# A change to a kernel

A Trainium2 kernel in raw Bass. Each change is traced through the code before it is run; then its result is given, and at the end why.

## The inputs

From the reference program:

~~~python
kernel_name = 'mk_vit_tower_d1_tok_img768_r4_f0a727'
~~~

The reference program's inputs, by name, type and shape:

~~~text
x: float32 [64, 3, 224, 224]
L0_tok_W_lin: float32 [192, 768]
L0_tok_b_lin: float32 [192]
L0_tok_cls_token: float32 [1, 192]
L0_attn_qkv_weight: float32 [576, 192]
L0_attn_proj_weight: float32 [192, 192]
L0_ffn_gate_weight: float32 [8, 192]
L0_ffn_gate_bias: float32 [8]
L0_ffn_w1: float32 [8, 128, 192]
L0_ffn_w2: float32 [8, 192, 128]
L0_ffn_w3: float32 [8, 128, 192]
L0_ffn_sw1: float32 [128, 192]
L0_ffn_sw2: float32 [192, 128]
L0_ffn_sw3: float32 [128, 192]
~~~

## The kernel

This version passes the check below. Parts that the changes do not touch are left out, as marked.

~~~python
from contextlib import ExitStack
import concourse.bass as bass
from concourse import mybir
F32 = mybir.dt.float32
F16 = mybir.dt.float16
ACT = mybir.ActivationFunctionType
ALU = mybir.AluOpType
AX = mybir.AxisListType
IMAGES = 64
CHANNELS, SIDE, GRID = 3, 224, 14
PS = SIDE // GRID
PATCHES = GRID * GRID
TOKENS = PATCHES + 1
PCHUNKS = CHANNELS * PS * PS // 128
TR = 99
SLOTS = 2 * TR
KEYS = (TR - 1, TR)
C = 192
KC = C // 2
HEADS, D = 12, 16
PAIRS = HEADS // 2
QUAD = 4
QUADS = HEADS // QUAD
QB = 32
VB = 32
EXPERTS, INTER = 8, 128
NE = EXPERTS + 1
EGROUPS = 4
TOTAL = IMAGES * TOKENS
LANES = 4
GT = 128 * LANES
FULL = TOTAL // GT
REST = (TOTAL - FULL * GT) // LANES
SX = 64.0
SW = 256.0
SS = SX * SW
# ... lines 37 to 41 left out
HB = 8
def reached(value):
    return not isinstance(value, int) or value > 0
def settle(eng, settled):
    eng.sem_inc(settled, 1)
class Index:
    def __init__(self, i, c, unroll=UNROLL, limit=IMAGES):
        self.i, self.c, self.unroll, self.limit = i, c, unroll, limit
    def back(self, d):
        return Index(self.i, self.c - d, self.unroll, self.limit)
# ... lines 52 to 54 left out
    def active(self):
        return not self.known or 0 <= self.unroll * self.i + self.c < self.limit
    def times(self, per, plus=0):
        return self.i * (self.unroll * per) + (self.c * per + plus)
    def halves(self, per, plus=0):
        return self.i * (self.unroll // 2 * per) + (self.c // 2 * per + plus)
    def quarters(self, per, plus=0):
        return self.i * (self.unroll // 4 * per) + (self.c // 4 * per + plus)
    def mod(self, m):
        return self.c % m
def vit_layer(nc, xp, w_lin, bias_cls, w_qkv, w_proj, w_gate, gate_bias, w13, w2,
              ident, before4, before8, out):
    hidden_dram = nc.dram_tensor("hidden_dram", [IMAGES, TOKENS, C], F32).ap()
    with ExitStack() as ctx:
        def sb(name, shape, dt=F32):
            return ctx.enter_context(nc.sbuf_tensor(name, shape, dt))
        def sem(name):
            return ctx.enter_context(nc.semaphore(name))
        with ExitStack():
            def stage(name, shape):
                return sb(name, shape)
            def split_pair(name, shape):
# ... lines 77 to 84 stand in the diff
            gbias = sb("gbias", [128, LANES, EXPERTS])
            bef4 = sb("bef4", [128, EGROUPS, EGROUPS])
            bef8 = sb("bef8", [128, EXPERTS, EXPERTS])
            eps = sb("eps", [128, 1])
            minus_half = sb("minus_half", [128, LANES])
            eps_qk = sb("eps_qk", [128, 1])
# ... lines 91 to 103 stand in the diff
            stats = sb("stats", [TR, 2, 6])
            meanvar = sb("meanvar", [TR, 2, 2])
            h_rstd = sb("h_rstd", [TR, 2])
            h_lnvar = sb("h_lnvar", [TR, 2])
            xnorm = sb("xnorm", [TR, 2, C])
            xT_hi = sb("xT_hi", [KC, 2, SLOTS], F16)
            xT_lo = sb("xT_lo", [KC, 2, SLOTS], F16)
            qk_sq = sb("qk_sq", [TR, 2 * HEADS, D])
            qk_var = sb("qk_var", [TR, 2 * HEADS])
            qk_lnvar = sb("qk_lnvar", [TR, 2 * HEADS])
            qk_rstd = sb("qk_rstd", [TR, 2 * HEADS])
            qk_norm = [sb(f"qk_norm{t}", [TR, 2 * HEADS, QB]) for t in range(2)]
            qT = [sb(f"qT{p}", [128, QUADS, SLOTS]) for p in range(2)]
            kT = [sb(f"kT{p}", [128, QUADS, SLOTS]) for p in range(2)]
            v = [sb(f"v{p}", [TR, 2, HEADS, VB]) for p in range(2)]
            prob = [sb(f"prob{q}", [TR, QUAD, 2, SLOTS]) for q in range(QUADS)]
            oT = [sb(f"oT{p}", [128, QUADS, SLOTS]) for p in range(2)]
            o_rden = sb("o_rden", [TR, 2, HEADS])
            o_norm = sb("o_norm", [TR, 2, C])
            onT_hi = sb("onT_hi", [KC, 2, SLOTS], F16)
            onT_lo = sb("onT_lo", [KC, 2, SLOTS], F16)
            h2 = [sb(f"h2{p}", [TR, 2, C]) for p in range(2)]
            w_loaded = [sem(f"w_loaded{n}") for n in range(len(weights))]
            consts_loaded = sem("consts_loaded")
# ... lines 128 to 133 stand in the diff
                @block.sync
                def _(sp):
                    for n, (f, _, _, dram) in enumerate(weights):
                        sp.dma_start(f[:], dram).then_inc(w_loaded[n], 16)
                    for tile, dram in others:
                        sp.dma_start(tile[:], dram).then_inc(consts_loaded, 16)
                    sp.wait_ge(consts_loaded, 16 * len(others))
                @block.scalar
                def _(act):
                    for n, (f, hi, _, _) in enumerate(weights):
                        act.wait_ge(w_loaded[n], 16)
                        if n == 0:
                            act.wait_ge(w_centred, 3)
                        act.activation(hi[:], f[:], ACT.Copy, scale=SW).then_inc(w_hi_done, 1)
                @block.vector
                def _(dve):
                    dve.wait_ge(w_loaded[0], 16)
                    for k in range(2):
                        qk = qkv_f[:, k, 0:2 * C].rearrange("p (h d) -> p h d", d=D)
                        dve.tensor_reduce(qk_mean[:, k, :], qk, AX.X, ALU.add).then_inc(w_centred, 1)
                    dve.wait_ge(w_centred, 2)
                    dve.tensor_scalar(qk_mean[:], qk_mean[:], 1.0 / D, None, ALU.mult).then_inc(w_lo_done, 1)
                    dve.wait_ge(w_lo_done, 1)
                    for k in range(2):
                        qk = qkv_f[:, k, 0:2 * C].rearrange("p (h d) -> p h d", d=D)
                        mean = qk_mean[:, k, :].unsqueeze(2).broadcast_to([KC, 2 * HEADS, D])
                        last = dve.tensor_tensor(qk, qk, mean, ALU.subtract)
# ... lines 161 to 168 stand in the diff
                    pool.memset(minus_half[:], -0.5)
                    pool.memset(eps_qk[:], (SS / SQ) ** 2 * EPS)
                    for t in range(2):
                        pool.memset(qk_norm[t][:], 0.0)
                    for p in range(2):
                        pool.memset(v[p][:], 0.0).then_inc(v_zeroed, 1)
                    pool.wait_ge(v_zeroed, 2)
                    for p in range(2):
                        last = pool.memset(v[p][:].rearrange("p t h e -> p (t h) e")[:, :, D:D + 1], 1.0)
                    last.then_inc(consts_set, 1)
                    pool.wait_ge(consts_set, 1)
        phase_a(nc, xp, hidden_dram, sem, locals())
        phase_b(nc, hidden_dram, out, sem, sb, locals())
def phase_a(nc, xp, hidden_dram, sem, bufs):
    (lin_f, qkv_hi, qkv_lo, proj_hi, proj_lo, id32, biascls, eps, eps_qk, xin,
     h, stats, meanvar, h_rstd, h_lnvar, xnorm, xT_hi, xT_lo, qk_sq, qk_var, qk_lnvar, qk_rstd,
     qk_norm, qT, kT, v, prob, oT, o_rden, o_norm, onT_hi, onT_lo, h2) = (
        bufs[n] for n in (
            "lin_f qkv_hi qkv_lo proj_hi proj_lo id32 biascls eps eps_qk xin "
            "h stats meanvar h_rstd h_lnvar xnorm xT_hi xT_lo qk_sq qk_var qk_lnvar qk_rstd "
            "qk_norm qT kT v prob oT o_rden o_norm onT_hi onT_lo h2").split())
    with ExitStack() as ctx:
# ... lines 191 to 197 left out
        hid = ps_hid[0:TR, 0:2 * C].rearrange("p (t c) -> p t c", t=2)
        x_feat = ps_qk[0:KC, 0:2 * SLOTS].rearrange("p (k s) -> p k s", k=2)
        qk_ps = ps_qk[0:TR, 0:2 * C].rearrange("p (h d) -> p h d", d=D)
        qkT_ps = ps_mix[:, 0:QUADS * TR].rearrange("p (b s) -> p b s", s=TR)
        o_feat = ps_mix[0:KC, 0:2 * SLOTS].rearrange("p (k s) -> p k s", k=2)
        o_tok = ps_mix[0:TR, 0:QUADS * 128].rearrange("p (h e) -> p h e", e=VB)
        tok = ps_mix[0:TR, 0:2 * C].rearrange("p (t c) -> p t c", t=2)
        sc = ps_sc[0:TR, :, 0:2 * SLOTS].rearrange("p h (m s) -> p h m s", m=2)
        o_quad = ps_o[:, 0:SLOTS]
        x_in = [sem(f"x_in{p}") for p in range(4)]
        h2_out = [sem(f"h2_out{p}") for p in range(2)]
        hid_done, xT_done, qk_done, v_done = sem("hid_done"), sem("xT_done"), sem("qk_done"), sem("v_done")
        qkT_done, sc_done, av_done = sem("qkT_done"), sem("sc_done"), sem("av_done")
        otok_done, onT_done, proj_done = sem("otok_done"), sem("onT_done"), sem("proj_done")
        xThi_done, sq_done, exp_done = sem("xThi_done"), sem("sq_done"), sem("exp_done")
        qkT_out, v_set, oT_out, onThi_done = sem("qkT_out"), sem("v_set"), sem("oT_out"), sem("onThi_done")
        h_done, stats_done, mv_done = sem("h_done"), sem("stats_done"), sem("mv_done")
        xnorm_done, xTlo_done, qkvar_done, qknorm_done = (
            sem("xnorm_done"), sem("xTlo_done"), sem("qkvar_done"), sem("qknorm_done"))
        rden_done, onorm_done, onTlo_done, h2_done = (
            sem("rden_done"), sem("onorm_done"), sem("onTlo_done"), sem("h2_done"))
# ... lines 219 to 225 stand in the diff
                for c in range(UNROLL):
                    step(Index(i, c))
            for k in range(IMAGES, IMAGES + 5):
                step(Index(0, k))
        block = ctx.enter_context(nc.Block())
        @block.sync
        def _(sp):
            def load(n):
                q = n.mod(4)
                if reached(n.times(1, -3)):
                    sp.wait_ge(hid_done, n.times(1, -3))
                sp.dma_start(xin[q][:], xp[n.times(1)]).then_inc(x_in[q], 16)
            def store(n):
                p = n.mod(2)
                sp.wait_ge(h2_done, n.times(1, 1))
                image = hidden_dram[n.times(1)]
                sp.dma_start(image[1:TOKENS].rearrange("(t p) c -> p t c", t=2),
                             h2[p][0:TR - 1, :, :]).then_inc(h2_out[p], 16)
                sp.dma_start(image[0:1], h2[p][TR - 1:TR, 1, :]).then_inc(h2_out[p], 16)
            def step(k):
                if k.active():
                    load(k)
                if k.back(5).active():
                    store(k.back(5))
# ... lines 250 to 253 left out
        def _(pe):
            def products(outs, lhs, rhs, chunks):
                (lhs_hi, lhs_lo), (rhs_hi, rhs_lo) = lhs, rhs
                for k in range(chunks):
                    pe.matmul(outs, lhs_hi(k), rhs_hi(k), start=(k == 0), stop=False)
                    pe.matmul(outs, lhs_hi(k), rhs_lo(k), start=False, stop=False)
                    last = pe.matmul(outs, lhs_lo(k), rhs_hi(k), start=False, stop=(k == chunks - 1))
                return last
            def embed(n, part):
# ... lines 263 to 269 left out
                for j in range(4 * part, 4 * part + 4):
                    t, k = j // PCHUNKS, j % PCHUNKS
                    last = pe.matmul(hid[:, t, :], xin[q][:, k, t * TR:(t + 1) * TR], lin_f[:, k, :],
                                     start=(k == 0), stop=(k == PCHUNKS - 1))
                if part == 2:
                    last.then_inc(hid_done, 1)
            def transpose_tokens(feat, src, done):
                for t in range(2):
                    for k in range(2):
                        last = pe.transpose(feat[:, k, t * TR:(t + 1) * TR], src[:, t, k * KC:(k + 1) * KC],
                                            id32[0:TR, 0:TR])
                last.then_inc(done, 1)
            def from_xT(outs, t, cols):
                s = slice(t * TR, (t + 1) * TR)
                return products(outs, (lambda k: xT_hi[:, k, s], lambda k: xT_lo[:, k, s]),
                                (lambda k: qkv_hi[:, k, cols], lambda k: qkv_lo[:, k, cols]), 2)
            def qk(n, t):
# ... lines 287 to 291 left out
                from_xT(ps_qk[0:TR, 0:2 * C], t, slice(0, 2 * C)).then_inc(qk_done, 1)
            def values(n, embedded):
                if embedded.active():
                    pe.wait_ge(h_done, embedded.times(1, 1))
                for t in range(2):
                    last = from_xT(hid[:, t, :], t, slice(2 * C, 3 * C))
                last.then_inc(v_done, 1)
            def transpose_qk(n, t, w):
# ... lines 300 to 304 left out
                for b in range(QUADS):
                    last = pe.transpose(qkT_ps[:, b, :], part[:, b, :], id32[0:TR, 0:TR])
                last.then_inc(qkT_done, 1)
            def scores(n, quad):
# ... lines 309 to 313 left out
                for m in range(2):
                    for place in range(QUAD):
                        rows = slice(QB * place, QB * place + QB)
                        last = pe.matmul(sc[:, place, m, :], kT[p][rows, quad, m * TR:(m + 1) * TR],
                                         qT[p][rows, quad, :], start=True, stop=True)
                last.then_inc(sc_done, 1)
            def attend(n, quad):
# ... lines 321 to 326 left out
                for m in range(2):
                    rows = slice(0, KEYS[m])
                    for place in range(QUAD):
                        last = pe.matmul(o_quad[VB * place:VB * place + VB, :], v[p][rows, m, QUAD * quad + place, :],
                                         prob[quad][rows, place, m, :], start=(m == 0), stop=(m == 1))
                last.then_inc(av_done, 1)
            def o_by_token(n, t, before, transposed):
# ... lines 334 to 341 left out
                for q in range(QUADS):
                    last = pe.transpose(ps_mix[0:TR, q * 128:(q + 1) * 128], oT[n.mod(2)][:, q, t * TR:(t + 1) * TR],
                                        id32[:])
                last.then_inc(otok_done, 1)
            def project(n):
                pe.wait_ge(onThi_done, n.times(1, 1))
                pe.wait_ge(onTlo_done, n.times(1, 1))
                for t in range(2):
                    s = slice(t * TR, (t + 1) * TR)
                    last = products(tok[:, t, :], (lambda k: onT_hi[:, k, s], lambda k: onT_lo[:, k, s]),
                                    (lambda k: proj_hi[:, k, :], lambda k: proj_lo[:, k, :]), 2)
                last.then_inc(proj_done, 1)
            def step(k):
                n1, n2, n3, n4, n5 = (k.back(d) for d in (1, 2, 3, 4, 5))
# ... lines 356 to 404 left out
        def _(act):
            act.preload_act_table_set("natural_log_exp_and_others")
            def xT_out(n):
# ... lines 408 to 410 left out
                act.activation(xT_hi[:], x_feat, ACT.Copy, scale=SX).then_inc(xThi_done, 1)
# ... lines 412 to 427 left out
            def qT_copy(n, t):
# ... lines 429 to 432 left out
                act.activation(qT[n.mod(2)][:, :, t * TR:(t + 1) * TR], qkT_ps, ACT.Copy).then_inc(qkT_out, 1)
            def oT_copy(n, quad):
# ... lines 435 to 438 left out
                act.activation(oT[n.mod(2)][:, quad, :], o_quad, ACT.Copy).then_inc(oT_out, 1)
            def exponent(n, quad, two):
# ... lines 441 to 444 left out
                places = slice(2 * two, 2 * two + 2)
# ... lines 446 to 448 left out
            def onT_out(n):
# ... lines 450 to 452 left out
                act.activation(onT_hi[:], o_feat, ACT.Copy, scale=SX).then_inc(onThi_done, 1)
            def step(k):
                n1, n2, n3, n4, n5 = (k.back(d) for d in (1, 2, 3, 4, 5))
# ... lines 456 to 487 left out
        def _(dve):
            settled = sem("dve_settled_a")
            def hidden(n):
# ... lines 491 to 499 left out
                settle(dve, settled)
                for t in range(2):
                    dve.bn_aggr(meanvar[:, t, :], stats[:, t, :]).then_inc(mv_done, 1)
            def norm_hidden(n):
# ... lines 504 to 506 left out
                for t in range(2):
                    last = dve.tensor_scalar(xnorm[:, t, :], h[n.mod(HB)][:, t, :], meanvar[:, t, 0:1],
                                             h_rstd[:, t:t + 1], ALU.subtract, ALU.mult)
                last.then_inc(xnorm_done, 1)
            def xT_out(n):
                dve.wait_ge(xThi_done, n.times(1, 1))
                dve.scalar_tensor_tensor(out=xT_lo[:], in0=x_feat, scalar=SX, in1=xT_hi[:],
                                         op0=ALU.mult, op1=ALU.subtract).then_inc(xTlo_done, 1)
# ... lines 515 to 517 left out
            def qk_normalise(n, t):
# ... lines 519 to 521 left out
                dve.tensor_tensor(qk_norm[t][:, :, 0:D], qk_ps,
                                  qk_rstd[:].unsqueeze(2).broadcast_to([TR, 2 * HEADS, D]),
                                  ALU.mult).then_inc(qknorm_done, 1)
# ... lines 525 to 530 left out
            def v_copy(n):
# ... lines 532 to 536 left out
                dve.tensor_scalar(own, ps_hid[0:TR, 0:2 * C].rearrange("p (h d) -> p h d", d=D), 1.0 / SS, None,
                                  ALU.mult).then_inc(v_set, 1)
            def o_out(n, t):
# ... lines 540 to 544 left out
                dve.tensor_tensor(o_norm[:, t, :].rearrange("p (h d) -> p h d", d=D), o_tok[:, :, 0:D],
                                  o_rden[:, t, :].unsqueeze(2).broadcast_to([TR, HEADS, D]),
                                  ALU.mult).then_inc(onorm_done, 1)
            def onT_out(n):
                dve.wait_ge(onThi_done, n.times(1, 1))
                dve.scalar_tensor_tensor(out=onT_lo[:], in0=o_feat, scalar=SX, in1=onT_hi[:],
                                         op0=ALU.mult, op1=ALU.subtract).then_inc(onTlo_done, 1)
            def residual(n):
# ... lines 553 to 556 left out
                dve.scalar_tensor_tensor(out=h2[p][:], in0=tok, scalar=1.0 / SS, in1=h[n.mod(HB)][:],
                                         op0=ALU.mult, op1=ALU.add).then_inc(h2_done, 1)
            def step(k):
                n1, n2, n3, n4, n5 = (k.back(d) for d in (1, 2, 3, 4, 5))
# ... lines 561 to 581 left out
                if n5.active():
                    residual(n5)
                if n4.active():
                    o_out(n4, 0)
                if n2.active():
                    v_copy(n2)
            run(dve.Fori, step)
def phase_b(nc, hidden_dram, out, sem, sb, bufs):
    w13_hi, w13_lo, w2_hi, w2_lo, gate_hi, gate_lo, id32, gbias, bef4, bef8, minus_half = (
        bufs[n] for n in "w13_hi w13_lo w2_hi w2_lo gate_hi gate_lo id32 gbias bef4 bef8 minus_half".split())
    with ExitStack() as ctx:
        def ps(name, shape, dt=F32):
            return ctx.enter_context(nc.psum_tensor(name, shape, dt))
        T, E, G = LANES, EXPERTS, EGROUPS
        hin = [sb(f"hin{p}", [128, T, C]) for p in range(2)]
        acc = [sb(f"acc{p}", [128, T, C]) for p in range(2)]
        bstats = sb("bstats", [128, T, 6])
# ... lines 599 to 607 stand in the diff
        in_lo = [sb(f"in_lo{p}", [INTER, GT], F16) for p in range(3)]
        half = sb("half", [128, T, E])
        score = sb("score", [128, T, E])
        biased = sb("biased", [128, T, E])
        gsum = sb("gsum", [128, T, G])
        cmp4 = sb("cmp4", [128, T, G, G])
        eq4 = sb("eq4", [128, T, G, G])
        rank4 = sb("rank4", [128, T, G])
        chosen4 = sb("chosen4", [128, T, G])
        drop4 = sb("drop4", [128, T, G])
        masked = sb("masked", [128, T, E])
        cmp8 = sb("cmp8", [128, T, E, E])
        eq8 = sb("eq8", [128, T, E, E])
        rank8 = sb("rank8", [128, T, E])
        wsel = sb("wsel", [128, T, E])
        den = sb("den", [128, T])
        rden = sb("rden", [128, T])
        comb = [sb(f"comb{p}", [128, T, E]) for p in range(2)]
        ps_h1 = [ps(f"ps_h1{b}", [128, 512]) for b in range(2)]
        ps_h3 = [ps(f"ps_h3{b}", [128, 512]) for b in range(2)]
        ps_y = [ps(f"ps_y{b}", [128, 512]) for b in range(2)]
        ps_x = [ps(f"ps_x{k}", [128, 512]) for k in range(2)]
        h_in = [sem(f"h_in{p}") for p in range(2)]
        acc_out = [sem(f"acc_out{p}") for p in range(2)]
        yT_done, gate_done, inner_done, y_done = sem("yT_done"), sem("gate_done"), sem("inner_done"), sem("y_done")
        yThi_done, tanh_done, silu_done, inhi_done = (
            sem("yThi_done"), sem("tanh_done"), sem("silu_done"), sem("inhi_done"))
        bst_done, bmv_done, bnorm_done, yTlo_done = (
            sem("bst_done"), sem("bmv_done"), sem("bnorm_done"), sem("yTlo_done"))
        route_step, route_done = sem("route_step"), sem("route_done")
        mul_done, inlo_done, acc_done = sem("mul_done"), sem("inlo_done"), sem("acc_done")
        bve_done, brstd_done = sem("bve_done"), sem("brstd_done")
# ... lines 640 to 642 left out
        GROUPS_B = FULL + 1
        def rows_of(g):
            return REST if g.known and g.i * 2 + g.c == LAST else 128
        def full(dram):
            return dram[0:FULL * GT].rearrange("(g p t) c -> g p t c", p=128, t=T)
        def part(dram, g):
            if rows_of(g) == 128:
                return full(dram)[g.times(1)]
            return dram[FULL * GT:TOTAL].rearrange("(p t) c -> p t c", t=T)
# ... lines 652 to 663 left out
        def _(sp):
            def load(g):
                p = g.mod(2)
                if reached(g.times(2 * NE, 2 - 4 * NE)):
                    sp.wait_ge(acc_done, g.times(2 * NE, 2 - 4 * NE))
                sp.dma_start(hin[p][0:rows_of(g)], part(tokens_in, g)).then_inc(h_in[p], 16)
            def store(g):
                p = g.mod(2)
                sp.wait_ge(acc_done, g.times(2 * NE, 2 * NE))
                sp.dma_start(part(tokens_out, g), acc[p][0:rows_of(g)]).then_inc(acc_out[p], 16)
            load(Index(0, 0, 2, GROUPS_B))
            load(Index(0, 1, 2, GROUPS_B))
            def body(g):
                if g.back(-2).active():
                    load(g.back(-2))
                store(g)
            run(sp.Fori, body)
            sp.wait_ge(acc_out[0], 16 * (FULL // 2 + 1))
            sp.wait_ge(acc_out[1], 16 * (FULL // 2))
        @block.tensor
        def _(pe):
            def transposes(g):
                R = rows_of(g)
# ... lines 687 to 696 stand in the diff
                pe.wait_ge(yThi_done, g.times(2, 2))
                pe.wait_ge(yTlo_done, g.times(2, 2))
# ... lines 699 to 708 stand in the diff
                if e == 0:
                    pe.wait_ge(yThi_done, g.times(2, 2))
# ... lines 711 to 723 stand in the diff
                pe.wait_ge(inlo_done, g.times(NE, e + 1))
                for half_no in range(2):
                    if reached(g.times(2 * NE, 2 * e + half_no - 1)):
                        pe.wait_ge(acc_done, g.times(2 * NE, 2 * e + half_no - 1))
                    for u in range(2):
                        t = 2 * half_no + u
                        s = slice(t * R, (t + 1) * R)
                        dst = ps_y[half_no][0:R, u * C:(u + 1) * C]
                        pe.matmul(dst, in_hi[b][:, s], w2_hi[:, e, :], start=True, stop=False)
                        pe.matmul(dst, in_hi[b][:, s], w2_lo[:, e, :], start=False, stop=False)
                        last = pe.matmul(dst, in_lo[b][:, s], w2_hi[:, e, :], start=False, stop=True)
                    last.then_inc(y_done, 1)
            first = Index(0, 0, 2, GROUPS_B)
            transposes(first)
            gate(first)
            def body(g):
                following = g.back(-1)
                for e in range(NE):
                    inner_products(g, e)
                    if e > 1:
                        outer_products(g, e - 2)
                    elif g.back(1).active():
                        outer_products(g.back(1), e + NE - 2)
                    if e == 3 and following.active():
                        transposes(following)
                    if e == 5 and following.active():
                        gate(following)
                if not following.active():
                    outer_products(g, NE - 2)
                    outer_products(g, NE - 1)
            run(pe.Fori, body)
        @block.scalar
        def _(act):
            def yT_out(g):
# ... lines 758 to 764 stand in the diff
                act.wait_ge(gate_done, g.times(1, 1))
                act.activation(half[0:R], ps_x[0][0:R, 0:T * E].rearrange("p (t e) -> p t e", e=E), ACT.Tanh,
                               scale=0.5 / SS).then_inc(tanh_done, 1)
            def silu(g, e):
                N, b = T * rows_of(g), (g.c + e) % 2
                act.wait_ge(inner_done, g.times(NE, e + 1))
                if reached(g.times(NE, e - 1)):
                    act.wait_ge(mul_done, g.times(NE, e - 1))
                act.activation(act1[b][:, 0:N], ps_h1[b][:, 0:N], ACT.Silu, scale=1.0 / SS).then_inc(silu_done, 1)
            def inner_first(g, e):
                N, b = T * rows_of(g), e % 3
                act.wait_ge(mul_done, g.times(NE, e + 1))
                if reached(g.times(2 * NE, 2 * e - 4)):
                    act.wait_ge(y_done, g.times(2 * NE, 2 * e - 4))
                act.activation(in_hi[b][:, 0:N], inner[b][:, 0:N], ACT.Copy).then_inc(inhi_done, 1)
            first = Index(0, 0, 2, GROUPS_B)
            yT_out(first)
            gate_out(first)
            def body(g):
                following = g.back(-1)
                for e in range(NE):
# ... lines 786 to 790 left out
                        gate_out(following)
            run(act.Fori, body)
        @block.vector
        def _(dve):
            settled = sem("dve_settled_b")
            def stats_of(g):
                R, p = rows_of(g), g.mod(2)
                dve.wait_ge(h_in[p], g.halves(16, 16))
                for t in range(T):
                    dve.bn_stats(bstats[0:R, t, :], hin[p][0:R, t, :]).then_inc(bst_done, 1)
                dve.wait_ge(bst_done, g.times(T, T))
                settle(dve, settled)
                for t in range(T):
                    dve.bn_aggr(bmv[0:R, t, :], bstats[0:R, t, :]).then_inc(bmv_done, 1)
            def normalise(g):
                R, p = rows_of(g), g.mod(2)
                dve.wait_ge(brstd_done, g.times(1, 1))
# ... lines 808 to 821 stand in the diff
            ROUTE_PARTS = (0, 3, 7, 11, 15, ROUTE_STEPS)
            def route(g, part_no):
                R, p = rows_of(g), g.mod(2)
                r = slice(0, R)
                n = [ROUTE_PARTS[part_no]]
                def then(ins):
                    n[0] += 1
                    ins.then_inc(route_step, 1)
                    dve.wait_ge(route_step, g.times(ROUTE_STEPS, n[0]))
                def ranks(values, cmp, eq, before, rank, M):
                    of_j = values[r].unsqueeze(2).broadcast_to([R, T, M, M])
                    of_i = values[r].unsqueeze(3).broadcast_to([R, T, M, M])
                    dve.tensor_tensor(cmp[r], of_j, of_i, ALU.is_gt)
                    then(dve.tensor_tensor(eq[r], of_j, of_i, ALU.is_equal))
                    then(dve.tensor_tensor(eq[r].rearrange("p t i j -> p t (i j)"),
                                           eq[r].rearrange("p t i j -> p t (i j)"),
                                           before[r].rearrange("p i j -> p (i j)").unsqueeze(1)
                                           .broadcast_to([R, T, M * M]), ALU.mult))
# ... lines 840 to 844 left out
                if part_no == 0:
                    dve.wait_ge(tanh_done, g.times(1, 1))
                    then(dve.tensor_scalar(score[r], half[r], 0.5, 0.5, ALU.mult, ALU.add))
# ... lines 848 to 852 left out
                if part_no == 2:
                    then(dve.tensor_scalar(chosen4[r], rank4[r], 1.5, None, ALU.is_lt))
                    then(dve.tensor_scalar(drop4[r], chosen4[r], 1e30, -1e30, ALU.mult, ALU.add))
                    by_two = [x[r].rearrange("p t g -> p (t g)").unsqueeze(2).broadcast_to([R, T * G, 2])
                              for x in (chosen4, drop4)]
                    in_groups = [x[r].rearrange("p t (g two) -> p (t g) two", two=2) for x in (biased, masked)]
                    then(dve.tensor_tensor(in_groups[1], in_groups[0], by_two[0], ALU.mult))
                    then(dve.tensor_tensor(in_groups[1], in_groups[1], by_two[1], ALU.add))
                if part_no == 3:
                    ranks(masked, cmp8, eq8, bef8, rank8, E)
                if part_no == 4:
                    then(dve.scalar_tensor_tensor(out=wsel[r], in0=rank8[r], scalar=1.5, in1=score[r],
                                                  op0=ALU.is_lt, op1=ALU.mult))
                    then(dve.tensor_reduce(den[r], wsel[r], AX.X, ALU.add))
                    then(dve.tensor_scalar(den[r], den[r], 1e-6, SS / SX * SA, ALU.add, ALU.mult))
                    then(dve.reciprocal(rden[r], den[r]))
                    dve.tensor_tensor(comb[p][r], wsel[r], rden[r].unsqueeze(2).broadcast_to([R, T, E]),
                                      ALU.mult).then_inc(route_done, 1)
                assert n[0] == ROUTE_PARTS[part_no + 1]
            def multiply(g, e):
                N, b = T * rows_of(g), (g.c + e) % 2
                dve.wait_ge(silu_done, g.times(NE, e + 1))
                if reached(g.times(NE, e - 2)):
# ... lines 876 to 886 stand in the diff
                    dve.wait_ge(route_done, g.times(1, 1))
                    if reached(g.halves(16)):
                        dve.wait_ge(acc_out[p], g.halves(16))
                before = hin[p] if e == 0 else acc[p]
                if reached(g.times(2 * NE, 2 * e)):
                    dve.wait_ge(acc_done, g.times(2 * NE, 2 * e))
                for half_no in range(2):
                    dve.wait_ge(y_done, g.times(2 * NE, 2 * e + half_no + 1))
                    if e < EXPERTS:
                        for u in range(2):
                            t = 2 * half_no + u
                            last = dve.scalar_tensor_tensor(
                                out=acc[p][0:R, t, :], in0=ps_y[half_no][0:R, u * C:(u + 1) * C],
                                scalar=comb[p][0:R, t, e:e + 1], in1=before[0:R, t, :],
                                op0=ALU.mult, op1=ALU.add)
                    else:
                        two = acc[p][0:R, 2 * half_no:2 * half_no + 2, :].rearrange("p t c -> p (t c)")
                        last = dve.scalar_tensor_tensor(out=two, in0=ps_y[half_no][0:R, 0:2 * C],
                                                        scalar=1.0 / (SA * SW), in1=two,
                                                        op0=ALU.mult, op1=ALU.add)
                    last.then_inc(acc_done, 1)
            first = Index(0, 0, 2, GROUPS_B)
            stats_of(first)
            normalise(first)
            yT_out(first)
            for part_no in range(3):
                route(first, part_no)
            def body(g):
# ... lines 915 to 924 stand in the diff
                        accumulate(g.back(1), e + NE - 2)
                    if e < 2:
                        route(g, e + 3)
                    if following.active():
                        if e == 1:
                            stats_of(following)
                        if e == 2:
                            normalise(following)
                        if e == 4:
                            yT_out(following)
# ... lines 935 to 941 stand in the diff
        @block.gpsimd
        def _(pool):
            settled = sem("pool_settled_b")
            def rstds(g):
                R = rows_of(g)
                pool.wait_ge(bmv_done, g.times(T, T))
                settle(pool, settled)
# ... lines 949 to 958 stand in the diff
           L0_ffn_sw3):
    import numpy as np
    import concourse.bacc as bacc
    from concourse.bass_utils import run_bass_kernel_spmd
    pixels = np.asarray(x).reshape(IMAGES, CHANNELS, GRID, PS, GRID, PS).transpose(0, 1, 3, 5, 2, 4)
    pixels = pixels.reshape(IMAGES, PCHUNKS, 128, PATCHES).transpose(0, 2, 1, 3)
    xp = np.zeros((IMAGES, 128, PCHUNKS, SLOTS), np.float32)
    xp[..., 0:TR] = pixels[..., 0:TR]
    xp[..., TR:SLOTS - 1] = pixels[..., TR - 1:PATCHES]
# ... lines 968 to 980 stand in the diff
        return np.ascontiguousarray(np.broadcast_to(np.tril(np.ones((m, m), np.float32), -1), (128, m, m)))
# ... lines 982 to 988 stand in the diff
    nc = bacc.Bacc("TRN2", target_bir_lowering=False, num_devices=1)
    ins = [nc.dram_tensor(n, a.shape, F32, kind="ExternalInput").ap() for n, a in arrays.items()]
    out = nc.dram_tensor("out", (IMAGES, TOKENS, C), F32, kind="ExternalOutput").ap()
    vit_layer(nc, *ins, out)
    r = run_bass_kernel_spmd(nc, [arrays], core_ids=[0])
    return r.results[0]["out"]
~~~

## The check

Each version is built for the chip and then run in the instruction-level simulator with its race detector on. The run must end, and the outputs must be finite and agree with the reference within bounds. A version can fail by a data race, a semaphore race, a deadlock, NaN or inf, wrong values, a read of memory that it has not written, or a refusal by the build. The simulator fills memory that was never written with NaN and refuses most reads of bytes that still belong to an earlier tile. The race detector takes semaphore waits and drains, with what follows from them, as order. Queue order serves between TensorE's matmuls and transposes, except in the row-tile case below; on another engine it does not order a compute instruction's write after an earlier compute instruction's read, whatever the distance. It also counts as data races, when nothing orders them, two engines on one PSUM bank and 32-partition quadrant, reads included; two matmuls from different row tiles of one tiling mode into one bank and quadrant; and two Pool instructions in which different Q7 cores both read or both write the same 16 partitions, the cores being counted from each operand's start partition. A wait on an engine's compute instruction covers its earlier compute instructions. Most reads of SBUF or PSUM bytes last written under another tensor's name are refused, padding included.

## Change 1, to the kernel above

~~~diff
--- before.py
+++ after.py
@@ -77,8 +77,8 @@
                 return sb(name + "_hi", shape, F16), sb(name + "_lo", shape, F16)
             qkv_hi, qkv_lo = split_pair("qkv", [KC, 2, 3 * C])
             proj_hi, proj_lo = split_pair("proj", [KC, 2, C])
-            gate_hi, gate_lo = split_pair("gate", [KC, 2, EXPERTS])
-            w13_hi, w13_lo = split_pair("w13", [KC, 2, NE, 2, INTER])
+            gate_hi, gate_lo = split_pair("gate", [128, 2, EXPERTS])
+            w13_hi, w13_lo = split_pair("w13", [128, 2, NE, 2, INTER])
             w2_hi, w2_lo = split_pair("w2", [INTER, NE, C])
             id32 = sb("id32", [128, 128])
             biascls = sb("biascls", [TR, 2, C])
@@ -91,13 +91,14 @@
             lin_f = stage("lin_f", [128, PCHUNKS, C])
             qkv_f = stage("qkv_f", [KC, 2, 3 * C])
             proj_f = stage("proj_f", [KC, 2, C])
-            gate_f = stage("gate_f", [KC, 2, EXPERTS])
-            w13_f = stage("w13_f", [KC, 2, NE, 2, INTER])
+            gate_f = stage("gate_f", [128, 2, EXPERTS])
+            w13_f = stage("w13_f", [128, 2, NE, 2, INTER])
             w2_f = stage("w2_f", [INTER, NE, C])
             qk_mean = stage("qk_mean", [KC, 2, 2 * HEADS])
             weights = [(qkv_f, qkv_hi, qkv_lo, w_qkv),
                        (proj_f, proj_hi, proj_lo, w_proj), (gate_f, gate_hi, gate_lo, w_gate),
                        (w13_f, w13_hi, w13_lo, w13), (w2_f, w2_hi, w2_lo, w2)]
+            tailed = [gate_f]
             others = [(lin_f, w_lin), (id32, ident), (biascls, bias_cls), (gbias, gate_bias), (bef4, before4), (bef8, before8)]
             xin = [sb(f"xin{p}", [128, PCHUNKS, SLOTS]) for p in range(4)]
             h = [sb(f"h{p}", [TR, 2, C]) for p in range(HB)]
@@ -128,6 +129,7 @@
             w_centred = sem("w_centred")
             w_hi_done = sem("w_hi_done")
             w_lo_done = sem("w_lo_done")
+            w_tail_done = sem("w_tail_done")
             consts_set = sem("consts_set")
             v_zeroed = sem("v_zeroed")
             with nc.Block() as block:
@@ -161,8 +163,26 @@
                     last.then_inc(w_centred, 1)
                     for n, (f, hi, lo, _) in enumerate(weights):
                         dve.wait_ge(w_hi_done, n + 1)
-                        dve.scalar_tensor_tensor(out=lo[:], in0=f[:], scalar=SW, in1=hi[:],
-                                                 op0=ALU.mult, op1=ALU.subtract).then_inc(w_lo_done, 1)
+                        if f in tailed:
+                            dve.scalar_tensor_tensor(out=lo[:, 0], in0=f[:, 0], scalar=SW, in1=hi[:, 0],
+                                                     op0=ALU.mult, op1=ALU.subtract)
+                            dve.tensor_copy(lo[0:64, 1], hi[0:64, 1])
+                            dve.memset(lo[64:128, 1], 0.0)
+                            dve.scalar_tensor_tensor(out=hi[64:128, 1], in0=f[64:128, 1], scalar=SW,
+                                                     in1=hi[64:128, 1], op0=ALU.mult,
+                                                     op1=ALU.subtract).then_inc(w_lo_done, 1)
+                        elif f is w13_f:
+                            dve.scalar_tensor_tensor(out=lo[:, 0], in0=f[:, 0], scalar=SW, in1=hi[:, 0],
+                                                     op0=ALU.mult, op1=ALU.subtract)
+                            dve.tensor_copy(lo[0:64, 1, :, 0, :], hi[0:64, 1, :, 0, :])
+                            dve.tensor_copy(lo[64:128, 1, :, 1, :], hi[64:128, 1, :, 1, :]).then_inc(w_tail_done, 1)
+                            dve.wait_ge(w_tail_done, 1)
+                            dve.scalar_tensor_tensor(out=hi[64:128, 1], in0=f[64:128, 1], scalar=SW,
+                                                     in1=hi[64:128, 1], op0=ALU.mult,
+                                                     op1=ALU.subtract).then_inc(w_lo_done, 1)
+                        else:
+                            dve.scalar_tensor_tensor(out=lo[:], in0=f[:], scalar=SW, in1=hi[:],
+                                                     op0=ALU.mult, op1=ALU.subtract).then_inc(w_lo_done, 1)
                 @block.gpsimd
                 def _(pool):
                     pool.memset(eps[:], EPS)
@@ -219,7 +239,7 @@
         hln_done, hrstd_done, qkln_done, qkrstd_done = (
             sem("hln_done"), sem("hrstd_done"), sem("qkln_done"), sem("qkrstd_done"))
         def run(fori, step):
-            first = 1
+            first = 2
             for k in range(first * UNROLL):
                 step(Index(0, k))
             with fori(first, IMAGES // UNROLL) as i:
@@ -599,9 +619,9 @@
         bmv = sb("bmv", [128, T, 2])
         bvareps = sb("bvareps", [128, T])
         brstd = sb("brstd", [128, T])
-        bnorm = sb("bnorm", [128, T, C])
-        yT_hi = [sb(f"yT_hi{p}", [KC, 2, GT], F16) for p in range(2)]
-        yT_lo = [sb(f"yT_lo{p}", [KC, 2, GT], F16) for p in range(2)]
+        bnorm = sb("bnorm", [128, T, 256])
+        yT_hi = [sb(f"yT_hi{p}", [128, 2, GT], F16) for p in range(2)]
+        yT_lo = [sb(f"yT_lo{p}", [128, 2, GT], F16) for p in range(2)]
         act1 = [sb(f"act1{p}", [INTER, GT]) for p in range(2)]
         inner = [sb(f"inner{p}", [INTER, GT]) for p in range(3)]
         in_hi = [sb(f"in_hi{p}", [INTER, GT], F16) for p in range(3)]
@@ -687,10 +707,10 @@
                 pe.wait_ge(bnorm_done, g.times(1, 1))
                 if reached(g.times(1)):
                     pe.wait_ge(tanh_done, g.times(1))
-                for k in range(2):
-                    for t in range(T):
-                        last = pe.transpose(ps_x[k][0:KC, t * R:(t + 1) * R], bnorm[0:R, t, k * KC:(k + 1) * KC],
-                                            id32[0:R, 0:R])
+                for t in range(T):
+                    s = slice(t * R, (t + 1) * R)
+                    for k in range(2):
+                        last = pe.transpose(ps_x[k][:, s], bnorm[0:R, t, k * 128:(k + 1) * 128], id32[0:R, 0:R])
                 last.then_inc(yT_done, 1)
             def gate(g):
                 R, p = rows_of(g), g.mod(2)
@@ -699,10 +719,11 @@
                 for t in range(T):
                     s = slice(t * R, (t + 1) * R)
                     dst = ps_x[0][0:R, t * E:(t + 1) * E]
-                    for k in range(2):
-                        pe.matmul(dst, yT_hi[p][:, k, s], gate_hi[:, k, :], start=(k == 0), stop=False)
-                        pe.matmul(dst, yT_hi[p][:, k, s], gate_lo[:, k, :], start=False, stop=False)
-                        last = pe.matmul(dst, yT_lo[p][:, k, s], gate_hi[:, k, :], start=False, stop=(k == 1))
+                    pe.matmul(dst, yT_hi[p][:, 0, s], gate_hi[:, 0], start=True, stop=False)
+                    pe.matmul(dst, yT_hi[p][:, 0, s], gate_lo[:, 0], start=False, stop=False)
+                    pe.matmul(dst, yT_lo[p][:, 0, s], gate_hi[:, 0], start=False, stop=False)
+                    pe.matmul(dst, yT_hi[p][:, 1, s], gate_hi[:, 1], start=False, stop=False)
+                    last = pe.matmul(dst, yT_lo[p][:, 1, s], gate_lo[:, 1], start=False, stop=True)
                 last.then_inc(gate_done, 1)
             def inner_products(g, e):
                 N, p, b = T * rows_of(g), g.mod(2), (g.c + e) % 2
@@ -711,13 +732,16 @@
                     pe.wait_ge(yTlo_done, g.times(2, 2))
                 if reached(g.times(NE, e - 1)):
                     pe.wait_ge(mul_done, g.times(NE, e - 1))
-                for w, bank in ((0, ps_h1[b]), (1, ps_h3[b])):
-                    for k in range(2):
-                        pe.matmul(bank[:, 0:N], w13_hi[:, k, e, w, :], yT_hi[p][:, k, 0:N],
-                                  start=(k == 0), stop=False)
-                        pe.matmul(bank[:, 0:N], w13_hi[:, k, e, w, :], yT_lo[p][:, k, 0:N], start=False, stop=False)
-                        last = pe.matmul(bank[:, 0:N], w13_lo[:, k, e, w, :], yT_hi[p][:, k, 0:N],
-                                         start=False, stop=(k == 1))
+                banks = (ps_h1[b][:, 0:N], ps_h3[b][:, 0:N])
+                y_hi, y_lo = yT_hi[p][:, :, 0:N], yT_lo[p][:, :, 0:N]
+                for w, bank in enumerate(banks):
+                    pe.matmul(bank, w13_hi[:, 0, e, w, :], y_hi[:, 0], start=True, stop=False)
+                    pe.matmul(bank, w13_hi[:, 0, e, w, :], y_lo[:, 0], start=False, stop=False)
+                    pe.matmul(bank, w13_lo[:, 0, e, w, :], y_hi[:, 0], start=False, stop=False)
+                    pe.matmul(bank, w13_hi[:, 1, e, w, :], y_hi[:, 1], start=False, stop=False)
+                for w, bank in enumerate(banks):
+                    rows = slice(64 * w, 64 * w + 64)
+                    last = pe.matmul(bank, w13_lo[rows, 1, e, w, :], y_lo[rows, 1], start=False, stop=True)
                 last.then_inc(inner_done, 1)
             def outer_products(g, e):
                 R, b = rows_of(g), e % 3
@@ -758,7 +782,7 @@
                 N, p = T * rows_of(g), g.mod(2)
                 act.wait_ge(yT_done, g.times(1, 1))
                 for k in range(2):
-                    act.activation(yT_hi[p][:, k, 0:N], ps_x[k][0:KC, 0:N], ACT.Copy,
+                    act.activation(yT_hi[p][:, k, 0:N], ps_x[k][:, 0:N], ACT.Copy,
                                    scale=SX).then_inc(yThi_done, 1)
             def gate_out(g):
                 R = rows_of(g)
@@ -808,14 +832,16 @@
                 if reached(g.times(1)):
                     dve.wait_ge(yT_done, g.times(1))
                 for t in range(T):
-                    last = dve.tensor_scalar(bnorm[0:R, t, :], hin[p][0:R, t, :], bmv[0:R, t, 0:1],
+                    dve.tensor_scalar(bnorm[0:R, t, 0:C], hin[p][0:R, t, :], bmv[0:R, t, 0:1],
+                                      brstd[0:R, t:t + 1], ALU.subtract, ALU.mult)
+                    last = dve.tensor_scalar(bnorm[0:R, t, C:256], hin[p][0:R, t, 128:C], bmv[0:R, t, 0:1],
                                              brstd[0:R, t:t + 1], ALU.subtract, ALU.mult)
                 last.then_inc(bnorm_done, 1)
             def yT_out(g):
                 N, p = T * rows_of(g), g.mod(2)
                 for k in range(2):
                     dve.wait_ge(yThi_done, g.times(2, k + 1))
-                    dve.scalar_tensor_tensor(out=yT_lo[p][:, k, 0:N], in0=ps_x[k][0:KC, 0:N], scalar=SX,
+                    dve.scalar_tensor_tensor(out=yT_lo[p][:, k, 0:N], in0=ps_x[k][:, 0:N], scalar=SX,
                                              in1=yT_hi[p][:, k, 0:N], op0=ALU.mult,
                                              op1=ALU.subtract).then_inc(yTlo_done, 1)
             ROUTE_STEPS = 19
@@ -876,11 +902,6 @@
                     dve.wait_ge(inlo_done, g.times(NE, e - 2))
                 dve.scalar_tensor_tensor(out=inner[e % 3][:, 0:N], in0=ps_h3[b][:, 0:N], scalar=SA / SS,
                                          in1=act1[b][:, 0:N], op0=ALU.mult, op1=ALU.mult).then_inc(mul_done, 1)
-            def inner_rest(g, e):
-                N, b = T * rows_of(g), e % 3
-                dve.wait_ge(inhi_done, g.times(NE, e + 1))
-                dve.tensor_tensor(in_lo[b][:, 0:N], inner[b][:, 0:N], in_hi[b][:, 0:N],
-                                  ALU.subtract).then_inc(inlo_done, 1)
             def accumulate(g, e):
                 R, p = rows_of(g), g.mod(2)
                 if e == 0:
@@ -915,10 +936,6 @@
                 following = g.back(-1)
                 for e in range(NE):
                     multiply(g, e)
-                    if e > 0:
-                        inner_rest(g, e - 1)
-                    elif g.back(1).active():
-                        inner_rest(g.back(1), NE - 1)
                     if e > 1:
                         accumulate(g, e - 2)
                     elif g.back(1).active():
@@ -935,7 +952,6 @@
                         if e > 5:
                             route(following, e - 6)
                 if not following.active():
-                    inner_rest(g, NE - 1)
                     accumulate(g, NE - 2)
                     accumulate(g, NE - 1)
             run(dve.Fori, body)
@@ -949,10 +965,18 @@
                 pool.tensor_scalar(bvareps[0:R], bmv[0:R, :, 1], EPS, None, ALU.add).then_inc(bve_done, 1)
                 pool.wait_ge(bve_done, g.times(1, 1))
                 pool.tensor_tensor(brstd[0:R], bvareps[0:R], minus_half[0:R], ALU.pow).then_inc(brstd_done, 1)
+            def inner_rest(g, e):
+                N, b = T * rows_of(g), e % 3
+                pool.wait_ge(inhi_done, g.times(NE, e + 1))
+                settle(pool, settled)
+                pool.tensor_tensor(in_lo[b][:, 0:N], inner[b][:, 0:N], in_hi[b][:, 0:N],
+                                   ALU.subtract).then_inc(inlo_done, 1)
             rstds(Index(0, 0, 2, GROUPS_B))
             def body(g):
-                if g.back(-1).active():
-                    rstds(g.back(-1))
+                for e in range(NE):
+                    if e == 1 and g.back(-1).active():
+                        rstds(g.back(-1))
+                    inner_rest(g, e)
             run(pool.Fori, body)
 def kernel(x, L0_tok_W_lin, L0_tok_b_lin, L0_tok_cls_token, L0_attn_qkv_weight, L0_attn_proj_weight,
            L0_ffn_gate_weight, L0_ffn_gate_bias, L0_ffn_w1, L0_ffn_w2, L0_ffn_w3, L0_ffn_sw1, L0_ffn_sw2,
@@ -968,13 +992,16 @@
     def chunked(w, rows):
         w = np.asarray(w).T
         return np.ascontiguousarray(w.reshape(w.shape[0] // rows, rows, w.shape[1]).transpose(1, 0, 2))
+    def tailed(w):
+        w = np.asarray(w).T
+        return np.ascontiguousarray(np.stack([w[0:128], np.concatenate([w[128:C], w[128:C]])], 1))
     bias_cls = np.empty((TR, 2, C), np.float32)
     bias_cls[:] = np.asarray(L0_tok_b_lin)
     bias_cls[TR - 1, 1] = np.asarray(L0_tok_cls_token)[0]
     w1 = np.concatenate([np.asarray(L0_ffn_w1), np.asarray(L0_ffn_sw1)[None]])
     w3 = np.concatenate([np.asarray(L0_ffn_w3), np.asarray(L0_ffn_sw3)[None]])
     w2 = np.concatenate([np.asarray(L0_ffn_w2), np.asarray(L0_ffn_sw2)[None]])
-    w13 = np.stack([w1, w3], 1).reshape(NE, 2, INTER, 2, KC).transpose(4, 3, 0, 1, 2)
+    w13 = tailed(np.stack([w1, w3], 1).reshape(NE * 2 * INTER, C)).reshape(128, 2, NE, 2, INTER)
     gate_bias = np.empty((128, LANES, EXPERTS), np.float32)
     gate_bias[:] = np.asarray(L0_ffn_gate_bias)
     def before(m):
@@ -982,7 +1009,7 @@
     arrays = {
         "xp": xp, "w_lin": chunked(L0_tok_W_lin, 128), "bias_cls": bias_cls,
         "w_qkv": chunked(L0_attn_qkv_weight, KC), "w_proj": chunked(L0_attn_proj_weight, KC),
-        "w_gate": chunked(L0_ffn_gate_weight, KC), "gate_bias": gate_bias,
+        "w_gate": tailed(L0_ffn_gate_weight), "gate_bias": gate_bias,
         "w13": np.ascontiguousarray(w13), "w2": np.ascontiguousarray(w2.transpose(2, 0, 1)),
         "ident": np.eye(128, dtype=np.float32), "before4": before(EGROUPS), "before8": before(EXPERTS),
     }
~~~

### Trace

1. The diff in order.
 - `gate_*`, `w13_*` and their `_f` stages go from 96 to 128 partitions.
 - List `tailed` and semaphore `w_tail_done` are added.
 - The DVE split loop gets two special branches.
 - Phase A `first` goes from 1 to 2.
 - `bnorm` widens to 256 columns; `yT_hi/lo` go to 128 partitions.
 - Transposes, gate and inner products are re-chunked (`ps_x`, `ps_h1`, `ps_h3`).
 - `yT_out` on ACT and DVE reads all partitions of `ps_x`.
 - `normalise` writes a second piece.
 - `inner_rest` moves from DVE to Pool (`in_lo`, `inlo_done`).
 - The host lays out `w13` and `w_gate` with a duplicated tail.

2. Space. Partition growth costs no bytes per partition. `bnorm` grows from 3072 to 4096 bytes. Summing the listed tensors gives about 158,600 bytes up to `h2` and 45,000 for phase B, so about 203,600 against roughly 208 KiB (212,992). That leaves over 9,000 bytes, so it fits.

3. Host layout. `tailed(w)` transposes to [192, out] and stacks rows 0..127 with rows 128..191 twice, giving [128, 2, out]. For `w13` the rows are NE*2*INTER = 2304, reshaped to (128, 2, 9, 2, 128), which matches `w13_f`. The gate gives [128, 2, 8]. Chunk 0 holds channels 0..127. In chunk 1, partitions 0..63 and 64..127 both hold channels 128..191.

4. Gate split on DVE. After `w_hi_done`, `lo[:, 0]` is the true residue. `lo[0:64, 1]` copies hi, `lo[64:128, 1]` is 0, and `hi[64:128, 1]` becomes `f*SW - hi`. Is the in-place write of hi racing with an earlier read? The first instruction reads column 0, and the copy reads partitions 0..63. The written bytes are disjoint from both. The in-place form reads and writes the same elements. Both SBUF inputs start at partition 64, so no cross-quadrant pair arises. `f in tailed` selects the gate by identity, and the other tensors are different objects.

5. w13 split. `lo[0:64, 1, :, 0, :]` and `lo[64:128, 1, :, 1, :]` copy hi. The second copy reads bytes that the next instruction overwrites, a write after read on one engine. `then_inc(w_tail_done, 1)` followed by `dve.wait_ge(w_tail_done, 1)` orders it, and the branch runs once, so the value 1 is exact. `lo[64:128,1,:,0]` and `lo[0:64,1,:,1]` stay unwritten; step 8 checks whether they are read. The last `w_lo_done` increment covers the earlier DVE instructions.

6. `first = 2`. The prologue runs k = 0..2*UNROLL-1 with `Index(0, k)`, and the loop then covers i = 2..IMAGES//UNROLL-1. The line with UNROLL is left out. `times` is linear in c. `halves` gives c//2*per, continuous for an even UNROLL, and `quarters` likewise for a multiple of 4. Buffers go by c mod 2, 4 or 8, and the loop already needs UNROLL to be a multiple of HB = 8. So k = 8 in the prologue names the same slot and thresholds as i = 1, c = 0. The epilogue `Index(0, IMAGES..)` is unchanged. No image is skipped or repeated.

7. `bnorm` and transposes. Columns 0..191 come from `hin`; 192..255 come from `hin[..., 128:C]`, 64 columns for 64. The last `then_inc(bnorm_done, 1)` covers both. Transposing columns 128..255 gives channels 128..191 twice, and all 128 partitions of `ps_x[k][:, s]` are written. For R = 80, N = 320, and the four slices cover 0..319. The reordered loop still ends with the last transpose carrying `yT_done`. The next `bnorm` write waits `yT_done >= g`. `ps_x` reuse is behind `tanh_done`, and gate waits `yThi_done` and `yTlo_done` at 2g+2, so both readers are finished before bank 0 is overwritten.

8. Values. Chunk 1 of `y_hi` times `w13_hi` sums y_hi·w_hi in rows 0..63 and y_hi·w_lo in rows 64..127. The missing y_lo·w_hi comes from `w13_lo[rows, 1, e, w, :]`: rows 0..63 for w = 0 and 64..127 for w = 1, exactly the two blocks copied in step 5. The unwritten blocks are never read. For the gate, `yT_lo[:,1]`·`gate_lo[:,1]` adds y_lo·w_hi plus a product with finite zeros. Chunk 0 keeps its three products. The result has the same three-term precision as before.

9. Row tiles. The half-height matmuls sit in different row tiles (0 and 64). Do they meet in one bank? w = 0 goes to `ps_h1[b]` and w = 1 to `ps_h3[b]`, separate banks. The matmuls before them in each bank are full height, another tiling mode, while the check names different row tiles of one mode. At e+2 the bank starts again with full-height products, after `mul_done`. Each bank only ever sees one 64-row tile. Both operands start at the same partition (0 or 64). Flags: one `start=True` per bank, with nothing else open in that bank, so the accumulation holds. Completion of both rests on `last.then_inc(inner_done, 1)`; the Trainium skill's TensorE page states that matmuls complete in program order, also across tiles.

10. `inner_rest` on Pool. Operands `inner`, `in_hi` and `in_lo` are all SBUF, start at partition 0 and are elementwise, so PSUM is not touched and every Q7 core keeps its own 16 partitions.
 - RAW: `inhi_done >= 9g+e+1` covers ACT's write of `in_hi`. ACT waited `mul_done >= 9g+e+1`, so `inner` is covered too.
 - WAR on `in_lo`: ACT's `inner_first` waited `y_done >= 18g+2e-4`, i.e. the outer product e-3 is finished.
 - WAR on `inner`: DVE `multiply` waits `inlo_done >= 9g+e-2`, i.e. Pool's e-3 is finished.
 - WAR on `in_hi`: ACT waits `mul_done` of e, and that multiply sits behind the same `inlo_done`, so it is transitive.
 - PE waits `inlo_done >= 9g+e+1`, which carries `in_hi` as well.
 For e = 0..2 of group 0 there are no earlier users. `pool_settled_b` has no printed wait, so more increments upset nothing.

11. Deadlock. Pool in group g runs inner_rest(g,0), rstds(g+1), inner_rest(g,1) and so on. `rstds(g+1)` waits for DVE `stats_of(g+1)` at e = 1. Before that DVE needs inlo counts 9g-2 and 9g-1, and accumulate(g-1, 7) and (g-1, 8), whose outer products need inlo up to 9g. Pool finished all of those in group g-1. The load of g+1 needs accumulate(g-1, 0), already past. DVE's `normalise(g+1)` at e = 2 follows accumulate(g, 0), which needs only inner_rest(g, 0), issued before `rstds`. ACT's loop lines are left out, yet inner_first(g,0) needs only mul(g,0) and older outer products. No cycle shows. Group 0 has its `rstds` before the loop. In group 24 `g.back(-1).active()` is false and nine inner_rests run, for 225 increments in all, matching PE's last wait 9*24+9.

12. Removed DVE calls. Their wait on `inhi_done` also protected DVE's later rewrite of `inner`. That protection now comes through `inlo_done`, as in step 10. The epilogue call for NE-1 is replaced by Pool's e = 8.

13. Weighing. No fault was found. The riskiest new access is the 64-row matmul accumulating onto full-height results in `ps_h1/ps_h3`, closed by `rows = slice(64 * w, 64 * w + 64)` giving each bank a single row tile. Next is the hi overwrite, closed by the `w_tail_done` wait. The forecast is that the version passes.

Verdict before the run: it passes the check (chance of passing: 87 in 100).

### Result

The version passed the check. It also gave the right result on a Trainium2 chip.

## Why change 1 passed

A near version failed with a data race:

~~~text
RaceCondition: Serialization hazard (Pool instruction with Q7 core 0 writing SBUF partitions 64-79 then Pool instruction with Q7 core 4 writing SBUF partitions 64-79): the earlier instruction is Pool instruction #5 and engine Pool is only synchronized with Pool instructions through #4 when the current instruction issues; two Q7 cores both reading, or both writing, the same 16 SBUF partitions at the same time can corrupt data and hang the Pool engine (seen on trn2 hardware). Make the Pool engine wait for the earlier instruction's completion before it issues the current one.
Earlier instruction:
I-105 :  PL Memset out=[dt.float16@gate_lo_set+1032:[[16, 64], [1, 8]]] mode=Const constant=0 
[cut]
~~~

From that version to this one:

~~~diff
--- before.py
+++ after.py
@@ -168,4 +168,5 @@
                                                      op0=ALU.mult, op1=ALU.subtract)
                             dve.tensor_copy(lo[0:64, 1], hi[0:64, 1])
+                            dve.memset(lo[64:128, 1], 0.0)
                             dve.scalar_tensor_tensor(out=hi[64:128, 1], in0=f[64:128, 1], scalar=SW,
                                                      in1=hi[64:128, 1], op0=ALU.mult,
@@ -185,7 +186,4 @@
                 @block.gpsimd
                 def _(pool):
-                    for f, _, lo, _ in weights:
-                        if f in tailed:
-                            pool.memset(lo[64:128, 1], 0.0)
                     pool.memset(eps[:], EPS)
                     pool.memset(minus_half[:], -0.5)
~~~

The easiest place to break it was the zeroing of `gate_lo` in partitions 64 to 127. The near version did it on Pool with `pool.memset(lo[64:128, 1], 0.0)`, and `pool.memset(eps[:], EPS)` followed with no wait.

The message names the earlier write as `gate_lo_set+1032`. With 16 elements per row, 64*16 + 8 = 1032, which is that slice. Cores are counted from the operand's start partition, so core 0 wrote partitions 64-79 there. A full-height memset gives those partitions to core 4. The cut message does not show the later instruction, which is likely the `eps` memset. The rule comes from the message and the stated check.

Here `dve.memset(lo[64:128, 1], 0.0)` does the zeroing and the Pool loop is gone. Every printed Pool operand then starts at partition 0, the moved `inner_rest` included, so each core keeps its own 16 partitions.

The other new risks are closed by printed lines. `w_tail_done` orders the copy out of `hi` before its in-place rewrite. `rows = slice(64 * w, 64 * w + 64)` gives each PSUM bank a single 64-row tile. `multiply` waits on `inlo_done` before reusing `inner`.

The trace in hindsight. The forecast was right. Steps 5, 9 and 10 decided it. Step 10 came nearest to the near version's fault, noting that Pool operands "start at partition 0" so every core keeps its own 16 partitions. It applied this to `inner_rest` only, and step 4 gave only the value that the DVE memset leaves, without asking what its engine choice avoided.

Recounted: 203,576 bytes in total, 2304 weight columns, offsets up to 320 in the short group, and 25*9 = 225 `inlo_done` increments.

Step 6 rested on the left-out UNROLL line; its "k = 8" takes the value to be 8. Step 11 rested partly on ACT's left-out loop lines. The pass settles both doubts for this version in the simulator.

To carry over. When a setup write to part of the partitions is added, check its engine: on Pool, a start at partition 64 beside a full-height Pool write with no wait puts two Q7 cores on the same 16 partitions.
